# A change to a kernel

A Trainium2 kernel in raw Bass. Each change is traced through the code before it is run; then its result is given, and at the end why.

## The inputs

From the reference program:

~~~python
kernel_name = 'mk_xattn_ffn_d1_seqx_r8_43a415'
~~~

The reference program's inputs, by name, type and shape:

~~~text
x: float32 [128, 64, 128]
ctx_1024: float32 [128, 64, 128]
L0_xattn_Wq: float32 [128, 128]
L0_xattn_bq: float32 [128]
L0_xattn_Wk: float32 [128, 128]
L0_xattn_bk: float32 [128]
L0_xattn_Wv: float32 [128, 128]
L0_xattn_bv: float32 [128]
L0_xattn_Wo: float32 [128, 128]
L0_xattn_bo: float32 [128]
L0_ffn_Wr: float32 [8, 128]
L0_ffn_br: float32 [8]
L0_ffn_W1: float32 [8, 512, 128]
L0_ffn_b1: float32 [8, 512]
L0_ffn_W2: float32 [8, 128, 512]
L0_ffn_b2: float32 [8, 128]
~~~

## The kernel

This version passes the check below. Parts that the changes do not touch are left out, as marked.

~~~python
import concourse.bass as bass
from concourse import mybir
from contextlib import ExitStack
import numpy as np
P = 128
D = 128
SEQ = 64
BATCH = 128
TOK = BATCH * SEQ
NT = TOK // P
GT = 4
NG = NT // GT
GW = GT * P
H = 16
DK = D // H
HP = H // 2
E = 8
F = 512
FC = F // P
CAP = TOK + P
NB = TOK // P + E
PADS = NB - TOK // P
ROWS = E * CAP + PADS * P
KR = 4
ST = 4 * GT
NS = NT // ST
RR = 8
RW = 2 * D + 4
ID = 2 * D
EPS = 1e-5
SCALE = float(1.0 / np.sqrt(np.float32(DK)))
C_ID, C_TRI, C_ONE, C_OB, C_JM, C_PREF, C_BASE, C_LIM, C_BLK, C_EPS, C_END = np.cumsum(
# ... lines 33 to 55 left out
    def __init__(self, it, r, ring):
        self.it, self.r, self.ring = it, r, ring
        self.n = it * ring + r
    def back(self, k):
        q, r = divmod(self.r - k, self.ring)
        return Step(self.it + q if q else self.it, r, self.ring)
def need(eng, sem, value):
    if not isinstance(value, int) or value > 0:
        eng.wait_ge(sem, value)
def steps(eng, first, last, ring, body, peel=0, tail=0):
    lo = -(-max(first, peel) // ring)
    hi = (last - tail) // ring
    for n in range(first, lo * ring):
        body(Step(n // ring, n % ring, ring))
    if hi - lo > 1:
        with eng.Fori(lo, hi) as it:
            for r in range(ring):
                body(Step(it, r, ring))
    else:
        hi = lo
    for n in range(hi * ring, last):
        body(Step(n // ring, n % ring, ring))
def build(nc, x, ctxT, wq, wk, wv, wo, bq, bk, bv, bo, wr, br, w1, b1, w2, b2, con, pad, ids, out):
    f32, i32 = mybir.dt.float32, mybir.dt.int32
    ALU, ACT, AX = mybir.AluOpType, mybir.ActivationFunctionType, mybir.AxisListType
    x_v = x.rearrange("(t p) d -> p t d", p=P)
    rows = nc.dram_tensor("rows", (ROWS, RW), f32).ap()
    ctx = ExitStack()
    with ctx:
        def sb(name, *shape, dt=f32):
            return ctx.enter_context(nc.sbuf_tensor(name, list(shape), dt))
        def sem(name):
            return ctx.enter_context(nc.semaphore(name))
        def sems(name, n):
            return [sem(f"{name}{i}") for i in range(n)]
        X = sb("X", P, NT, D)
        BIG = sb("BIG", P, 3 * TOK)
        QT = BIG[:, 0:TOK]
        KT = BIG[:, TOK:2 * TOK]
        V = BIG[:, 2 * TOK:3 * TOK]
        C = sb("C", P, C_END)
        ident, tri, ones = C[:, C_ID:C_ID + P], C[:, C_TRI:C_TRI + P], C[:, C_ONE:C_ONE + P]
        WQ, WK, WV, WO = (sb(n, P, D) for n in ("WQ", "WK", "WV", "WO"))
        BV, BO = sb("BV", P, D), sb("BO", P, D)
        BQK = sb("BQK", P, 2)
        WR, BR = sb("WR", P, E), sb("BR", P, E)
        STAT = sb("STAT", P, GT, 6)
        MS = sb("MS", P, 4, GT)
        MV = sb("MV", P, 2, 2, GT)
        SD = sb("SD", P, 2, GT)
        RSTD = sb("RSTD", P, GT)
        QS = sb("QS", P, KR, P)
        KJ = sb("KJ", P, KR, 2, 4, SEQ)
        KM = sb("KM", P, KR, 2, H, SEQ)
        SB = sb("SB", P, 2, H * SEQ)
        MX = sb("MX", P, 2, H)
        PT = sb("PT", P, 2, HP, P)
        XN = SB[:].rearrange("p r (t d) -> p (r t) d", d=D)[:, 0:2 * GT, :].rearrange("p (r t) d -> p r t d", r=2)
        XNT = SB[:, 1, :].rearrange("p (r w) -> p r w", r=2)
        CT = PT[:, 0].rearrange("p (r a) d -> p r (a d)", r=2)
        VP = sb("VP", P, 2, 2, HP, 32)
        RD = sb("RD", P, P)
        OT = sb("OT", P, 2, P)
        def big(at, *shape):
            n = int(np.prod(shape))
            v = BIG[:, at:at + n]
            if len(shape) == 2:
                v = v.rearrange("p (a b) -> p a b", a=shape[0])
            if len(shape) == 3:
                v = v.rearrange("p (a b c) -> p a b c", a=shape[0], b=shape[1])
            return v, at + n
        at = 0
        RG, at = big(at, NT, RW)
        X1T, at = big(at, ST * P)
        STAT2, at = big(at, ST, 6)
        MS2, at = big(at, 4, ST)
        MV2, at = big(at, 1, 2, ST)
        SD2, at = big(at, 1, ST)
        RSTD2, at = big(at, ST)
        LG, at = big(at, ST, E)
        TOP, at = big(at, ST)
        HOT, at = big(at, ST + 1, E)
        PREF, at = big(at, ST, E)
        BASE, at = big(at, E)
        POS, at = big(at, ST + 1, E)
        DEST, at = big(at, ST)
        PADR, at = big(at, RW)
        CMP, at = big(at, NB * E)
        TE, at = big(at, 6, E)
        TB, at = big(at, 4, NB)
        B1, at = big(at, E, FC)
        B2, at = big(at, E, D)
        RT, at = big(at, RR, RW)
        XT, at = big(at, 2, P)
        km = KM[:].rearrange("p r b h k -> p (r b h k)")
        W2 = km[:, E * F:2 * E * F].rearrange("p (e c d) -> p e c d", e=E, c=FC)
        HT = SB[:, 0, :].rearrange("p (r f) -> p r f", r=2)
        YO = SB[:, 1, :].rearrange("p (r d) -> p r d", r=RR)
        W1S = PT[:].rearrange("p r a b -> p (r a b)").rearrange("p (r f) -> p r f", r=4)
        assert at <= 3 * TOK
        IDS = sb("IDS", P, NT, dt=i32)
        DESTI = sb("DESTI", P, NS, ST, dt=i32)
        TABI = sb("TABI", 1, 2, NB, dt=i32)
        CNTI = sb("CNTI", 1, E, dt=i32)
        PS = ctx.enter_context(nc.psum_tensor("PS", [P, 8 * 512], f32))
        def bank(k, n=1):
            return PS[:, 512 * k:512 * (k + n)]
        con_in, con2_in, w2_in = sem("con_in"), sem("con2_in"), sem("w2_in")
        x_in, ct_in = sems("x_in", 2), sems("ct_in", 2)
        stat_done, mv_done, sd_done, rstd_done, xn_done = (sem(n) for n in ("stat_done", "mv_done", "sd_done", "rstd_done", "xn_done"))
# ... lines 166 to 174 left out
        wo_done, x1_done = sem("wo_done"), sem("x1_done")
        half_done, gap_done, half2, gap2 = (sem(n) for n in ("half_done", "gap_done", "half2", "gap2"))
        stat2, mv2, sd2, rstd2, xn2 = (sem(n) for n in ("stat2", "mv2", "sd2", "rstd2", "xn2"))
        x1c_done, id_done, xt2_done, x1t_ready = (sem(n) for n in ("x1c_done", "id_done", "xt2_done", "x1t_ready"))
        lg_done, lg_ready, top_done, eq_done, pref_done, best_done, hot_done = (
            sem(n) for n in ("lg_done", "lg_ready", "top_done", "eq_done", "pref_done", "best_done", "hot_done"))
        rank_done, base_first, pos_done, posm_done, dest_done, desti_done = (
# ... lines 182 to 184 left out
        padr_in, pads_out, pad_out = sem("padr_in"), sem("pads_out"), sem("pad_out")
        cnt_ready, tab_step, tab_ready = sem("cnt_ready"), sem("tab_step"), sem("tab_ready")
        rt_in, w1_in, y_out = sems("rt_in", RR), sems("w1_in", 4), sems("y_out", RR)
        w1_all = sem("w1_all")
        bx_done, bxt_ready, h_done, hb_done, h_ready = (sem(n) for n in ("bx_done", "bxt_ready", "h_done", "hb_done", "h_ready"))
        y_done, yx_done, yo_ready = sem("y_done"), sem("yx_done"), sem("yo_ready")
        block = ctx.enter_context(nc.Block())
        @block.sync
        def _(sp):
            for dst, src in ((C[:], con), (WQ[:], wq), (WK[:], wk), (WV[:], wv), (BQK[:, 0:1], bq),
                             (BQK[:, 1:2], bk), (WO[:], wo), (BV[:], bv), (BO[:], bo), (WR[:], wr),
                             (BR[:], br), (IDS[:], ids)):
                sp.dma_start(dst, src).then_inc(con_in, 16)
            def load_group(s):
                def go(before):
                    if before:
                        sp.wait_ge(stat_done, s.n - 1)
                    sp.dma_start(X[:, bass.ds(s.n * GT, GT), :], x_v[:, bass.ds(s.n * GT, GT), :]).then_inc(x_in[s.r], 16)
                    if before:
                        sp.wait_ge(v_done, s.n - 1)
                        sp.wait_ge(k_done, s.n - 1)
                    sp.dma_start(CT[:, s.r, :], ctxT[:, bass.ds(s.n * GW, GW)]).then_inc(ct_in[s.r], 16)
                go(not isinstance(s.n, int) or s.n >= 2)
            steps(sp, 0, NG, 2, load_group, peel=2)
            sp.wait_ge(q_kept, NG)
            sp.wait_ge(zeroed, 2)
            def spread(s):
                need(sp, s_done, s.n - KR + 1)
                sp.dma_start(QS[:, s.r, :], QT[:, bass.ds(s.n * P, P)]).then_inc(qs_in[s.r], 16)
                sp.wait_ge(kj_done, s.n + 1)
                for g in range(4):
                    r = slice(32 * g, 32 * g + 32)
                    sp.dma_start(KM[r, s.r, :, 4 * g:4 * g + 4, :], KJ[r, s.r]).then_inc(km_in[s.r], 16)
            steps(sp, 0, NT, KR, spread, peel=4)
            sp.wait_ge(s_done, NT)
            sp.dma_start(km[:, 0:E * F], w1).then_inc(w1_all, 16)
            sp.dma_start(W2, w2).then_inc(w2_in, 16)
            sp.wait_ge(vp_done, NT)
            for r in range(KR):
                sp.wait_ge(qs_in[r], 16 * (NT // KR))
            sp.dma_start(PADR[:], pad).then_inc(padr_in, 16)
            sp.dma_start(B1[:], b1).then_inc(w2_in, 16)
            sp.dma_start(B2[:], b2).then_inc(w2_in, 16)
            sp.wait_ge(padr_in, 16)
            for k in range(PADS):
                sp.dma_start(rows[E * CAP + k * P:E * CAP + (k + 1) * P, :], PADR[:]).then_inc(pads_out, 16)
            sp.wait_ge(cnt_ready, 1)
            for e in range(E // 2):
                end = sp.value_load(CNTI[0:1, e:e + 1], min_val=0, max_val=ROWS - P)
                sp.dma_start(rows[bass.ds(end, P), :], PADR[:]).then_inc(pads_out, 16)
            sp.wait_ge(tab_ready, 1)
            sp.wait_ge(w1_all, 16)
            sp.wait_ge(pads_out, 16 * (PADS + E))
            sp.wait_ge(routed, 16 * NT)
            def load_block(s):
                whole = not isinstance(s.n, int)
                if whole or s.n < NB:
                    row = sp.value_load(TABI[0:1, 0, bass.ds(s.n, 1)], min_val=0, max_val=ROWS - P)
                    need(sp, y_out[s.r], 16 * s.it)
                    sp.dma_start(RT[:, s.r, :], rows[bass.ds(row, P), :]).then_inc(rt_in[s.r], 16)
                if whole or s.n >= 3:
                    b = s.back(3)
                    ex = sp.value_load(TABI[0:1, 1, bass.ds(b.n, 1)], min_val=0, max_val=E - 1)
                    need(sp, h_done, b.n - 3)
                    sp.dma_start(W1S[:, b.r % 4, :], km[:, bass.ds(ex * F, F)]).then_inc(w1_in[b.r % 4], 16)
            steps(sp, 0, NB + 3, RR, load_block, peel=RR, tail=3)
        @block.gpsimd
        def _(pool):
            nc.gpsimd.memset(KM[:], 0.0).then_inc(zeroed, 1)
            nc.gpsimd.memset(VP[:], 0.0).then_inc(zeroed, 1)
            pool.wait_ge(bo_ready, 1)
            def add_bias(s):
                pool.wait_ge(xn_done, s.n + 1)
                g = X[:, bass.ds(s.n * GT, GT), :]
                nc.gpsimd.tensor_tensor(g, g, BO[:].unsqueeze(1).to_broadcast([P, GT, D]), ALU.add).then_inc(xb_done, 1)
            steps(pool, 0, NG, 2, add_bias)
            jmask = C[:, C_JM:C_JM + 4 * SEQ].rearrange("p (j k) -> p j k", j=4)
            pool.wait_ge(k_kept, NG)
            pool.wait_ge(v_kept, NG)
            pool.wait_ge(zeroed, 2)
            def masks(s):
                whole = not isinstance(s.n, int)
                if whole or s.n < NT:
                    need(pool, km_in[s.r], 64 * s.it)
                    for b in range(2):
                        k = KT[:, bass.ds(s.n * P + SEQ * b, SEQ)].unsqueeze(1).to_broadcast([P, 4, SEQ])
                        last = nc.gpsimd.tensor_tensor(KJ[:, s.r, b], k, jmask, ALU.mult)
                    last.then_inc(kj_done, 1)
                if whole or s.n >= 3:
                    t = s.back(3)
                    need(pool, od_done, t.n - 1)
                    for z in range(2):
                        dst = VP[:, t.r % 2].rearrange("p b (c z) m -> p (b c) z m", z=2)[:, :, z, 16 * z:16 * z + 16].rearrange("p g (r w) -> p g r w", w=DK)
                        v = V[:, bass.ds(t.n * P, P)].rearrange("p (g z w) -> p g z w", z=2, w=DK)[:, :, z, :].unsqueeze(2).to_broadcast([P, 8, 2, DK])
                        own = C[:, C_OB:C_OB + 16].rearrange("p (r w) -> p r w", w=DK).unsqueeze(1).to_broadcast([P, 8, 2, DK])
                        last = nc.gpsimd.tensor_tensor(dst, v, own, ALU.mult)
                    last.then_inc(vp_done, 1)
            steps(pool, 0, NT + 3, KR, masks, peel=8, tail=3)
            last_row, last_token = pool.to_reg(ROWS - 1), pool.to_reg(TOK - 1)
            pool.wait_ge(x1_done, NT)
            for r in range(KR):
                pool.wait_ge(qs_in[r], 16 * (NT // KR))
            nc.gpsimd.tensor_copy(RG[:, :, ID:ID + 1].bitcast(i32), IDS[:].unsqueeze(2)).then_inc(id_done, 1)
            pool.wait_ge(id_done, 1)
            def route(s):
                pool.wait_ge(dest_done, s.n + 1)
                nc.gpsimd.tensor_copy(DESTI[:, s.r, :], DEST[:]).then_inc(desti_done, 1)
                pool.wait_ge(desti_done, s.n + 1)
                pool.wait_ge(x1c_done, s.n + 1)
                pool.sem_inc(sent, 1)
                for t in range(ST):
                    at = s.n * ST + t
                    nc.gpsimd.indirect_dma_start(
                        out=rows, out_offset=bass.IndirectOffsetOnAxis(ap=DESTI[:, s.r, t:t + 1], axis=0),
                        in_=RG[:, bass.ds(at, 1), :].rearrange("p a w -> p (a w)"), in_offset=None,
                        bounds_check=last_row, oob_is_err=False).then_inc(routed, 16)
            steps(pool, 0, NS, NS, route)
            def home(s):
                pool.wait_ge(yo_ready, s.n + 1)
                pool.sem_inc(sent, 1)
                nc.gpsimd.indirect_dma_start(
                    out=out, out_offset=bass.IndirectOffsetOnAxis(ap=RT[:, s.r, ID:ID + 1].bitcast(i32), axis=0),
                    in_=YO[:, s.r, :], in_offset=None, bounds_check=last_token, oob_is_err=False).then_inc(y_out[s.r], 16)
            steps(pool, 0, NB, RR, home)
            for r in range(RR):
                pool.wait_ge(y_out[r], 16 * (NB // RR))
        @block.scalar
        def _(act):
            act.wait_ge(con_in, 16 * 12)
            def root(s, dst, src, mv, sd, rstd):
                need(act, rstd, s.n + 1 - s.ring)
                act.wait_ge(mv, s.n + 1)
                nc.scalar.activation(dst[:, s.r, :], src[:, s.r, 1, :], ACT.Sqrt, bias=C[:, C_EPS:C_EPS + 1]).then_inc(sd, 1)
            def keep(t):
                whole = not isinstance(t.n, int)
                if whole or t.n < NG:
                    root(t, SD, MV, mv_done, sd_done, rstd_done)
                if not whole and t.n < 1:
                    return
                s = t.back(1)
                act.wait_ge(xt_done, s.n + 1)
                need(act, q_done, s.n - 1)
                nc.scalar.copy(XNT[:, s.r, :], bank(s.r)).then_inc(xnt_ready, 1)
                act.wait_ge(k_done, s.n + 1)
                nc.scalar.activation(KT[:, bass.ds(s.n * GW, GW)], bank(4 + s.r), ACT.Identity, bias=BQK[:, 1:2]).then_inc(k_kept, 1)
                act.wait_ge(q_done, s.n + 1)
                nc.scalar.activation(QT[:, bass.ds(s.n * GW, GW)], bank(2 + s.r), ACT.Identity, bias=BQK[:, 0:1]).then_inc(q_kept, 1)
            steps(act, 0, NG + 1, 2, keep, peel=4, tail=1)
            def softmax(s):
                if isinstance(s.n, int) and s.n >= NT:
                    pass
                else:
                    act.wait_ge(sub_done, s.n + 1)
                    nc.scalar.activation(SB[:, s.r, :], SB[:, s.r, :], ACT.Exp, scale=SCALE).then_inc(exp_done, 1)
                if isinstance(s.n, int) and s.n < 1:
                    return
                b = s.back(1)
                act.wait_ge(pt_done, b.n + 1)
                need(act, od_done, b.n - 1)
                nc.scalar.copy(PT[:, b.r].rearrange("p a b -> p (a b)"), bank(4, 2)).then_inc(pt_ready, 1)
            steps(act, 0, NT + 1, 2, softmax, peel=4, tail=1)
            act.wait_ge(x1_done, NT)
            for r in range(KR):
                act.wait_ge(qs_in[r], 16 * (NT // KR))
            def stage3(s):
                root(s, SD2, MV2, mv2, sd2, rstd2)
                nc.scalar.copy(RG[:, bass.ds(s.n * ST, ST), D:2 * D], X[:, bass.ds(s.n * ST, ST), :]).then_inc(x1c_done, 1)
                need(act, lg_done, s.n)
                for j in range(4):
                    act.wait_ge(xt2_done, s.n * 4 + j + 1)
                    nc.scalar.copy(X1T[:, j * GW:(j + 1) * GW], bank(j)).then_inc(x1t_ready, 1)
            steps(act, 0, NS, 1, stage3, peel=1)
            def ffn(s):
                if not (isinstance(s.n, int) and s.n >= NB):
                    act.wait_ge(bx_done, s.n + 1)
                    need(act, h_done, s.n - 1)
                    nc.scalar.copy(XT[:, s.r % 2, :], bank(s.r % 2)[:, 0:P]).then_inc(bxt_ready, 1)
                if isinstance(s.n, int) and s.n < 1:
                    return
                b = s.back(1)
                act.wait_ge(hb_done, b.n + 1)
                nc.scalar.activation(HT[:, b.r % 2, :], HT[:, b.r % 2, :], ACT.Relu).then_inc(h_ready, 1)
            act.wait_ge(padr_in, 16)
            act.wait_ge(cnt_ready, 1)
            for e in range(E // 2, E):
                end = act.value_load(CNTI[0:1, e:e + 1], min_val=0, max_val=ROWS - P)
                act.dma_start(rows[bass.ds(end, P), :], PADR[:]).then_inc(pads_out, 16)
            act.wait_ge(lg_done, NS)
            steps(act, 0, NB + 1, 4, ffn, peel=4, tail=1)
        @block.vector
        def _(dve):
            dve.wait_ge(con_in, 16 * 12)
            dve.wait_ge(bo_mm, 1)
            nc.vector.tensor_tensor(BO[:], bank(0)[:, 0:D], BO[:], ALU.add).then_inc(bo_ready, 1)
            def moments(src, s, tiles, bufs, stat, half, gap, mv, done):
                n = s.n
                st, ms, mvs, _ = bufs
                need(dve, half, n)
                need(dve, mv, n)
                for t in range(tiles):
                    last = nc.vector.bn_stats(st[:, t, :], src(t))
                last.then_inc(stat, 1)
                dve.wait_ge(stat, n + 1)
                m0, m1, v0, v1 = (st[:, :, k] for k in (1, 4, 2, 5))
                nc.vector.tensor_tensor(ms[:, 0, :], m0, m1, ALU.add)
                nc.vector.tensor_tensor(ms[:, 1, :], v0, v1, ALU.add)
                nc.vector.tensor_tensor(ms[:, 2, :], m0, m1, ALU.subtract).then_inc(half, 1)
                dve.wait_ge(half, n + 1)
                need(dve, done, n + 1 - s.ring)
                nc.vector.tensor_scalar(mvs[:, s.r, 0, :], ms[:, 0, :], 0.5, None, ALU.mult)
                nc.vector.scalar_tensor_tensor(ms[:, 3, :], ms[:, 2, :], 0.25, ms[:, 2, :], ALU.mult, ALU.mult).then_inc(gap, 1)
                dve.wait_ge(gap, n + 1)
                nc.vector.scalar_tensor_tensor(mvs[:, s.r, 1, :], ms[:, 1, :], 1.0 / D, ms[:, 3, :], ALU.mult, ALU.add).then_inc(mv, 1)
            def normalise(src, dst, s, tiles, bufs, root, sd, rstd, done):
                n = s.n
                _, _, mvs, inv = bufs
                need(dve, done, n)
                dve.wait_ge(sd, n + 1)
                nc.vector.reciprocal(inv[:], root[:, s.r, :]).then_inc(rstd, 1)
                dve.wait_ge(rstd, n + 1)
                for t in range(tiles):
                    last = nc.vector.tensor_scalar(dst(t), src(t), mvs[:, s.r, 0, t:t + 1], inv[:, t:t + 1], ALU.subtract, ALU.mult)
                last.then_inc(done, 1)
            def stage1(s):
                whole = not isinstance(s.n, int)
                if whole or s.n < NG:
                    dve.wait_ge(x_in[s.r], 16 * (s.it + 1))
                    xg = X[:, bass.ds(s.n * GT, GT), :]
                    moments(lambda t: xg[:, t, :], s, GT, (STAT, MS, MV, RSTD), stat_done, half_done, gap_done, mv_done, xn_done)
                if whole or 1 <= s.n < NG + 1:
                    b = s.back(1)
                    need(dve, xt_done, b.n - 1)
                    xb = X[:, bass.ds(b.n * GT, GT), :]
                    normalise(lambda t: xb[:, t, :], lambda t: XN[:, b.r, t, :], b, GT, (STAT, MS, MV, RSTD), SD, sd_done, rstd_done, xn_done)
                if not whole and s.n < 2:
                    return
                b = s.back(2)
                dve.wait_ge(v_done, b.n + 1)
                nc.vector.tensor_copy(V[:, bass.ds(b.n * GW, GW)], bank(6 + b.r)).then_inc(v_kept, 1)
            steps(dve, 0, NG + 2, 2, stage1, peel=4, tail=2)
            def stage2(s):
                whole = not isinstance(s.n, int)
                if whole or s.n < NT:
# ... lines 428 to 433 left out
                    nc.vector.tensor_tensor(SB[:, s.r].rearrange("p (h k) -> p h k", h=H), sc,
                                            MX[:, s.r, :].unsqueeze(2).to_broadcast([P, H, SEQ]), ALU.subtract).then_inc(sub_done, 1)
                if whole or s.n >= 3:
                    b = s.back(3)
                    dve.wait_ge(wo_done, b.n + 1)
                    xt = X[:, bass.ds(b.n, 1), :].rearrange("p a d -> p (a d)")
                    nc.vector.tensor_tensor(xt, bank(6 + b.r)[:, 256:384], xt, ALU.add).then_inc(x1_done, 1)
                if whole or 2 <= s.n < NT + 2:
                    b = s.back(2)
                    need(dve, ot_ready, b.n)
                    dve.wait_ge(od_done, b.n + 1)
                    nc.vector.reciprocal(RD[:], bank(6 + b.r)[:, 128:256]).then_inc(rd_done, 1)
                    dve.wait_ge(rd_done, b.n + 1)
                    need(dve, wo_done, b.n - 1)
                    nc.vector.tensor_tensor(OT[:, b.r, :], bank(6 + b.r)[:, 0:128], RD[:], ALU.mult).then_inc(ot_ready, 1)
            dve.wait_ge(xb_done, NG)
            steps(dve, 0, NT + 3, 2, stage2, peel=4, tail=3)
# ... lines 451 to 455 left out
            nc.vector.tensor_copy(BASE[:], C[:, C_BASE:C_BASE + E]).then_inc(base_carry, 1)
            def stage3(s):
                whole = not isinstance(s.n, int)
                bufs = (STAT2, MS2, MV2, RSTD2)
                if whole or s.n < NS:
                    xg = X[:, bass.ds(s.n * ST, ST), :]
                    moments(lambda t: xg[:, t, :], s, ST, bufs, stat2, half2, gap2, mv2, xn2)
                b = s.back(1)
                if whole or s.n >= 1:
                    need(dve, dest_done, b.n)
                    need(dve, desti_done, b.n)
                    dve.wait_ge(lg_done, b.n + 1)
                    nc.vector.tensor_tensor(LG[:], bank(5)[:, 0:ST * E].rearrange("p (t e) -> p t e", e=E),
                                            BR[:].unsqueeze(1).to_broadcast([P, ST, E]), ALU.add).then_inc(lg_ready, 1)
                    dve.wait_ge(lg_ready, b.n + 1)
                    nc.vector.tensor_reduce(TOP[:], LG[:], axis=AX.X, op=ALU.max).then_inc(top_done, 1)
                    dve.wait_ge(top_done, b.n + 1)
                    nc.vector.tensor_tensor(PREF[:], LG[:], TOP[:].unsqueeze(2).to_broadcast([P, ST, E]), ALU.is_ge).then_inc(eq_done, 1)
                    dve.wait_ge(eq_done, b.n + 1)
                    nc.vector.tensor_tensor(LG[:], PREF[:], C[:, C_PREF:C_PREF + E].unsqueeze(1).to_broadcast([P, ST, E]), ALU.mult).then_inc(pref_done, 1)
                    dve.wait_ge(pref_done, b.n + 1)
                    nc.vector.tensor_reduce(TOP[:], LG[:], axis=AX.X, op=ALU.max).then_inc(best_done, 1)
                    dve.wait_ge(best_done, b.n + 1)
                    need(dve, rank_done, b.n)
                    nc.vector.tensor_tensor(HOT[:, 0:ST, :], LG[:], TOP[:].unsqueeze(2).to_broadcast([P, ST, E]), ALU.is_ge).then_inc(hot_done, 1)
                if whole or s.n < NS:
                    xg = X[:, bass.ds(s.n * ST, ST), :]
                    rg = RG[:, bass.ds(s.n * ST, ST), :]
                    normalise(lambda t: xg[:, t, :], lambda t: rg[:, t, 0:D], s, ST, bufs, SD2, sd2, rstd2, xn2)
                if whole or s.n >= 1:
                    dve.wait_ge(rank_done, b.n + 1)
                    dve.wait_ge(base_carry, b.n + 1)
                    dve.wait_ge(hot_done, b.n + 1)
                    nc.vector.tensor_tensor(POS[:], bank(4)[:, 0:(ST + 1) * E].rearrange("p (t e) -> p t e", e=E),
                                            BASE[:].unsqueeze(1).to_broadcast([P, ST + 1, E]), ALU.add).then_inc(pos_done, 1)
                    dve.wait_ge(pos_done, b.n + 1)
                    nc.vector.tensor_copy(BASE[:], POS[:, ST, :]).then_inc(base_carry, 1)
                    nc.vector.tensor_tensor(LG[:], POS[:, 0:ST, :], HOT[:, 0:ST, :], ALU.mult).then_inc(posm_done, 1)
                    dve.wait_ge(posm_done, b.n + 1)
                    nc.vector.tensor_reduce(DEST[:], LG[:], axis=AX.X, op=ALU.add).then_inc(dest_done, 1)
# ... lines 496 to 499 left out
            def link(ins):
                made[0] += 1
                ins.then_inc(tab_step, 1)
                dve.wait_ge(tab_step, made[0])
            def row(k):
                return TE[0:1, k, :]
# ... lines 506 to 525 left out
            link(nc.vector.tensor_scalar(TB[0:1, 2, :], TB[0:1, 0, :], float(E - 1), None, ALU.min))
            nc.vector.tensor_copy(TABI[:, 1, :], TB[0:1, 2, :]).then_inc(tab_ready, 1)
            dve.wait_ge(w2_in, 48)
            dve.wait_ge(tab_ready, 1)
            def ffn(s):
                whole = not isinstance(s.n, int)
                if whole or s.n < NB:
                    ex = dve.value_load(TABI[0:1, 1, bass.ds(s.n, 1)], min_val=0, max_val=E - 1)
                    dve.wait_ge(h_done, s.n + 1)
                    need(dve, y_done, s.n - 1)
                    nc.vector.tensor_tensor(HT[:, s.r % 2, :].rearrange("p (c t) -> p c t", c=FC),
                                            bank(2 + s.r % 2).rearrange("p (c t) -> p c t", c=FC),
                                            B1[:, bass.ds(ex, 1), :].rearrange("p a c -> p (a c)").unsqueeze(2).to_broadcast([P, FC, P]),
                                            ALU.add).then_inc(hb_done, 1)
                if whole or s.n >= 1:
                    b = s.back(1)
                    exb = dve.value_load(TABI[0:1, 1, bass.ds(b.n, 1)], min_val=0, max_val=E - 1)
                    need(dve, y_out[b.r], 16 * b.it)
                    dve.wait_ge(y_done, b.n + 1)
                    nc.vector.tensor_tensor(YO[:, b.r, :], bank(4 + b.r % 2)[:, 0:D],
                                            B2[:, bass.ds(exb, 1), :].rearrange("p a c -> p (a c)"), ALU.add).then_inc(yx_done, 1)
                    dve.wait_ge(yx_done, b.n + 1)
                    nc.vector.tensor_tensor(YO[:, b.r, :], YO[:, b.r, :], RT[:, b.r, D:2 * D], ALU.add).then_inc(yo_ready, 1)
            steps(dve, 0, NB + 1, RR, ffn, peel=RR, tail=1)
        @block.tensor
        def _(pe):
            pe.wait_ge(con_in, 16 * 12)
            nc.tensor.matmul(bank(0)[:, 0:D], BV[:], WO[:], start=True, stop=True).then_inc(bo_mm, 1)
            pe.wait_ge(bo_ready, 1)
            def stage1(s):
                whole = not isinstance(s.n, int)
                pe.wait_ge(xn_done, s.n + 1)
                need(pe, xnt_ready, s.n - 1)
                for t in range(GT):
                    last = nc.tensor.transpose(bank(s.r)[:, t * P:(t + 1) * P], XN[:, s.r, t, :], ident)
                last.then_inc(xt_done, 1)
                pe.wait_ge(ct_in[s.r], 16 * (s.it + 1))
                need(pe, k_kept, s.n - 1)
                nc.tensor.matmul(bank(4 + s.r), WK[:], CT[:, s.r, :], start=True, stop=True).then_inc(k_done, 1)
                need(pe, v_kept, s.n - 1)
                for b in range(2 * GT):
                    for r in range(2):
                        h = slice(SEQ * r, SEQ * r + SEQ)
                        last = nc.tensor.matmul(bank(6 + s.r)[h, b * SEQ:(b + 1) * SEQ], CT[:, s.r, b * SEQ:(b + 1) * SEQ],
                                                WV[:, h], start=True, stop=True)
                last.then_inc(v_done, 1)
                pe.wait_ge(xnt_ready, s.n + 1)
                need(pe, q_kept, s.n - 1)
                nc.tensor.matmul(bank(2 + s.r), WQ[:], XNT[:, s.r, :], start=True, stop=True).then_inc(q_done, 1)
# ... lines 575 to 622 left out
            def stage3(s):
                whole = not isinstance(s.n, int)
                if whole or s.n >= 1:
                    b = s.back(1)
                    pe.wait_ge(hot_done, b.n + 1)
                    need(pe, pos_done, b.n)
                    sums = bank(4)[:, 0:(ST + 1) * E]
                    nc.tensor.matmul(sums, tri, HOT[:].rearrange("p t e -> p (t e)"), start=True, stop=False)
                    for t in range(ST):
                        last = nc.tensor.matmul(sums[:, (t + 1) * E:].rearrange("p (t e) -> p t e", e=E), ones,
                                                HOT[:, t:t + 1, :].to_broadcast([P, ST - t, E]), start=False, stop=t == ST - 1)
                    last.then_inc(rank_done, 1)
                if whole or s.n < NS:
                    pe.wait_ge(xn2, s.n + 1)
                    for j in range(4):
                        need(pe, x1t_ready, s.n * 4 - 3 + j)
                        for t in range(GT):
                            last = nc.tensor.transpose(bank(j)[:, t * P:(t + 1) * P], RG[:, s.n * ST + j * GT + t, 0:D], ident)
                        last.then_inc(xt2_done, 1)
                    need(pe, lg_ready, s.n)
                    for t in range(ST):
                        if t % GT == 0:
                            pe.wait_ge(x1t_ready, s.n * 4 + t // GT + 1)
                        last = nc.tensor.matmul(bank(5)[:, t * E:(t + 1) * E], X1T[:, t * P:(t + 1) * P], WR[:], start=True, stop=True)
                    last.then_inc(lg_done, 1)
            steps(pe, 0, NS + 1, NS, stage3)
            pe.wait_ge(w2_in, 48)
            pe.wait_ge(tab_ready, 1)
            def transpose_rows(s):
                whole = not isinstance(s.n, int)
                pe.wait_ge(rt_in[s.r], 16 * (s.it + 1))
                need(pe, bxt_ready, s.n - 1)
                nc.tensor.transpose(bank(s.r % 2)[:, 0:P], RT[:, s.r, 0:D], ident).then_inc(bx_done, 1)
            def ffn(s):
                whole = not isinstance(s.n, int)
                if whole or s.n < NB:
                    transpose_rows(s)
                if whole or 1 <= s.n < NB + 1:
                    b = s.back(1)
                    pe.wait_ge(bxt_ready, b.n + 1)
                    pe.wait_ge(w1_in[b.r % 4], 16 * (2 * b.it + b.r // 4 + 1))
                    need(pe, hb_done, b.n - 1)
                    for c in range(FC):
                        last = nc.tensor.matmul(bank(2 + b.r % 2)[:, c * P:(c + 1) * P], W1S[:, b.r % 4, c * P:(c + 1) * P],
                                                XT[:, b.r % 2, :], start=True, stop=True)
                    last.then_inc(h_done, 1)
                if whole or s.n >= 2:
                    b = s.back(2)
                    ex = pe.value_load(TABI[0:1, 1, bass.ds(b.n, 1)], min_val=0, max_val=E - 1)
                    pe.wait_ge(h_ready, b.n + 1)
                    need(pe, yx_done, b.n - 1)
                    for c in range(FC):
                        w = W2[:, bass.ds(ex, 1), c, :].rearrange("p a d -> p (a d)")
                        last = nc.tensor.matmul(bank(4 + b.r % 2)[:, 0:D], HT[:, b.r % 2, c * P:(c + 1) * P], w,
                                                start=c == 0, stop=c == FC - 1)
                    last.then_inc(y_done, 1)
            steps(pe, 0, NB + 2, RR, ffn, peel=RR, tail=2)
def kernel(x, ctx_1024, L0_xattn_Wq, L0_xattn_bq, L0_xattn_Wk, L0_xattn_bk, L0_xattn_Wv, L0_xattn_bv,
# ... lines 681 to 683 left out
    def lay(a):
        return np.ascontiguousarray(a)
# ... lines 686 to 703 left out
    args = [nc.dram_tensor("in_" + k, a.shape, mybir.dt.from_np(a.dtype), kind="ExternalInput").ap()
            for k, a in arrays.items()]
    out = nc.dram_tensor("out", (TOK, D), mybir.dt.float32, kind="ExternalOutput").ap()
# ... lines 707 to 710 left out
~~~

## The check

Each version is built for the chip and then run in the instruction-level simulator with its race detector on. The run must end, and the outputs must be finite and agree with the reference within bounds. A version can fail by a data race, a semaphore race, a deadlock, NaN or inf, wrong values, a read of memory that it has not written, or a refusal by the build. The simulator fills memory that was never written with NaN and refuses most reads of bytes that still belong to an earlier tile. The race detector takes semaphore waits and drains, with what follows from them, as order. Queue order serves between TensorE's matmuls and transposes, except in the row-tile case below; on another engine it does not order a compute instruction's write after an earlier compute instruction's read, whatever the distance. It also counts as data races, when nothing orders them, two engines on one PSUM bank and 32-partition quadrant, reads included; two matmuls from different row tiles of one tiling mode into one bank and quadrant; and two Pool instructions in which different Q7 cores both read or both write the same 16 partitions, the cores being counted from each operand's start partition. A wait on an engine's compute instruction covers its earlier compute instructions. Most reads of SBUF or PSUM bytes last written under another tensor's name are refused, padding included.

## Change 1, to the kernel above

~~~diff
--- before.py
+++ after.py
@@ -25,8 +25,8 @@
 ST = 4 * GT
 NS = NT // ST
 RR = 8
-RW = 2 * D + 4
-ID = 2 * D
+ID, MU, RS = D, D + 1, D + 2
+RW = D + 4
 EPS = 1e-5
 SCALE = float(1.0 / np.sqrt(np.float32(DK)))
 C_ID, C_TRI, C_ONE, C_OB, C_JM, C_PREF, C_BASE, C_LIM, C_BLK, C_EPS, C_END = np.cumsum(
@@ -88,7 +88,7 @@
             return ctx.enter_context(nc.semaphore(name))
         def sems(name, n):
             return [sem(f"{name}{i}") for i in range(n)]
-        X = sb("X", P, NT, D)
+        X = sb("X", P, NT, RW)
         BIG = sb("BIG", P, 3 * TOK)
         QT = BIG[:, 0:TOK]
         KT = BIG[:, TOK:2 * TOK]
@@ -125,13 +125,12 @@
                 v = v.rearrange("p (a b c) -> p a b c", a=shape[0], b=shape[1])
             return v, at + n
         at = 0
-        RG, at = big(at, NT, RW)
+        X1N, at = big(at, ST, D)
         X1T, at = big(at, ST * P)
         STAT2, at = big(at, ST, 6)
         MS2, at = big(at, 4, ST)
-        MV2, at = big(at, 1, 2, ST)
-        SD2, at = big(at, 1, ST)
-        RSTD2, at = big(at, ST)
+        VAR2, at = big(at, ST)
+        SD2, at = big(at, ST)
         LG, at = big(at, ST, E)
         TOP, at = big(at, ST)
         HOT, at = big(at, ST + 1, E)
@@ -146,6 +145,7 @@
         B1, at = big(at, E, FC)
         B2, at = big(at, E, D)
         RT, at = big(at, RR, RW)
+        RN, at = big(at, 4, P)
         XT, at = big(at, 2, P)
         km = KM[:].rearrange("p r b h k -> p (r b h k)")
         W2 = km[:, E * F:2 * E * F].rearrange("p (e c d) -> p e c d", e=E, c=FC)
@@ -175,7 +175,7 @@
         wo_done, x1_done = sem("wo_done"), sem("x1_done")
         half_done, gap_done, half2, gap2 = (sem(n) for n in ("half_done", "gap_done", "half2", "gap2"))
         stat2, mv2, sd2, rstd2, xn2 = (sem(n) for n in ("stat2", "mv2", "sd2", "rstd2", "xn2"))
-        x1c_done, id_done, xt2_done, x1t_ready = (sem(n) for n in ("x1c_done", "id_done", "xt2_done", "x1t_ready"))
+        id_done, xt2_done, x1t_ready = (sem(n) for n in ("id_done", "xt2_done", "x1t_ready"))
         lg_done, lg_ready, top_done, eq_done, pref_done, best_done, hot_done = (
             sem(n) for n in ("lg_done", "lg_ready", "top_done", "eq_done", "pref_done", "best_done", "hot_done"))
         rank_done, base_first, pos_done, posm_done, dest_done, desti_done = (
@@ -185,7 +185,7 @@
         padr_in, pads_out, pad_out = sem("padr_in"), sem("pads_out"), sem("pad_out")
         cnt_ready, tab_step, tab_ready = sem("cnt_ready"), sem("tab_step"), sem("tab_ready")
         rt_in, w1_in, y_out = sems("rt_in", RR), sems("w1_in", 4), sems("y_out", RR)
-        w1_all = sem("w1_all")
+        w1_all, rn_done = sem("w1_all"), sem("rn_done")
         bx_done, bxt_ready, h_done, hb_done, h_ready = (sem(n) for n in ("bx_done", "bxt_ready", "h_done", "hb_done", "h_ready"))
         y_done, yx_done, yo_ready = sem("y_done"), sem("yx_done"), sem("yo_ready")
         block = ctx.enter_context(nc.Block())
@@ -199,7 +199,7 @@
                 def go(before):
                     if before:
                         sp.wait_ge(stat_done, s.n - 1)
-                    sp.dma_start(X[:, bass.ds(s.n * GT, GT), :], x_v[:, bass.ds(s.n * GT, GT), :]).then_inc(x_in[s.r], 16)
+                    sp.dma_start(X[:, bass.ds(s.n * GT, GT), 0:D], x_v[:, bass.ds(s.n * GT, GT), :]).then_inc(x_in[s.r], 16)
                     if before:
                         sp.wait_ge(v_done, s.n - 1)
                         sp.wait_ge(k_done, s.n - 1)
@@ -233,7 +233,6 @@
                 end = sp.value_load(CNTI[0:1, e:e + 1], min_val=0, max_val=ROWS - P)
                 sp.dma_start(rows[bass.ds(end, P), :], PADR[:]).then_inc(pads_out, 16)
             sp.wait_ge(tab_ready, 1)
-            sp.wait_ge(w1_all, 16)
             sp.wait_ge(pads_out, 16 * (PADS + E))
             sp.wait_ge(routed, 16 * NT)
             def load_block(s):
@@ -242,12 +241,7 @@
                     row = sp.value_load(TABI[0:1, 0, bass.ds(s.n, 1)], min_val=0, max_val=ROWS - P)
                     need(sp, y_out[s.r], 16 * s.it)
                     sp.dma_start(RT[:, s.r, :], rows[bass.ds(row, P), :]).then_inc(rt_in[s.r], 16)
-                if whole or s.n >= 3:
-                    b = s.back(3)
-                    ex = sp.value_load(TABI[0:1, 1, bass.ds(b.n, 1)], min_val=0, max_val=E - 1)
-                    need(sp, h_done, b.n - 3)
-                    sp.dma_start(W1S[:, b.r % 4, :], km[:, bass.ds(ex * F, F)]).then_inc(w1_in[b.r % 4], 16)
-            steps(sp, 0, NB + 3, RR, load_block, peel=RR, tail=3)
+            steps(sp, 0, NB, RR, load_block, peel=RR)
         @block.gpsimd
         def _(pool):
             nc.gpsimd.memset(KM[:], 0.0).then_inc(zeroed, 1)
@@ -255,7 +249,7 @@
             pool.wait_ge(bo_ready, 1)
             def add_bias(s):
                 pool.wait_ge(xn_done, s.n + 1)
-                g = X[:, bass.ds(s.n * GT, GT), :]
+                g = X[:, bass.ds(s.n * GT, GT), 0:D]
                 nc.gpsimd.tensor_tensor(g, g, BO[:].unsqueeze(1).to_broadcast([P, GT, D]), ALU.add).then_inc(xb_done, 1)
             steps(pool, 0, NG, 2, add_bias)
             jmask = C[:, C_JM:C_JM + 4 * SEQ].rearrange("p (j k) -> p j k", j=4)
@@ -284,19 +278,18 @@
             pool.wait_ge(x1_done, NT)
             for r in range(KR):
                 pool.wait_ge(qs_in[r], 16 * (NT // KR))
-            nc.gpsimd.tensor_copy(RG[:, :, ID:ID + 1].bitcast(i32), IDS[:].unsqueeze(2)).then_inc(id_done, 1)
-            pool.wait_ge(id_done, 1)
+            nc.gpsimd.tensor_copy(X[:, :, ID:ID + 1].bitcast(i32), IDS[:].unsqueeze(2)).then_inc(id_done, 1)
+            nc.gpsimd.memset(X[:, :, RS + 1:RW], 0.0).then_inc(id_done, 1)
+            pool.wait_ge(id_done, 2)
             def route(s):
                 pool.wait_ge(dest_done, s.n + 1)
                 nc.gpsimd.tensor_copy(DESTI[:, s.r, :], DEST[:]).then_inc(desti_done, 1)
                 pool.wait_ge(desti_done, s.n + 1)
-                pool.wait_ge(x1c_done, s.n + 1)
                 pool.sem_inc(sent, 1)
                 for t in range(ST):
-                    at = s.n * ST + t
                     nc.gpsimd.indirect_dma_start(
                         out=rows, out_offset=bass.IndirectOffsetOnAxis(ap=DESTI[:, s.r, t:t + 1], axis=0),
-                        in_=RG[:, bass.ds(at, 1), :].rearrange("p a w -> p (a w)"), in_offset=None,
+                        in_=X[:, s.n * ST + t, :], in_offset=None,
                         bounds_check=last_row, oob_is_err=False).then_inc(routed, 16)
             steps(pool, 0, NS, NS, route)
             def home(s):
@@ -314,11 +307,11 @@
             def root(s, dst, src, mv, sd, rstd):
                 need(act, rstd, s.n + 1 - s.ring)
                 act.wait_ge(mv, s.n + 1)
-                nc.scalar.activation(dst[:, s.r, :], src[:, s.r, 1, :], ACT.Sqrt, bias=C[:, C_EPS:C_EPS + 1]).then_inc(sd, 1)
+                nc.scalar.activation(dst, src, ACT.Sqrt, bias=C[:, C_EPS:C_EPS + 1]).then_inc(sd, 1)
             def keep(t):
                 whole = not isinstance(t.n, int)
                 if whole or t.n < NG:
-                    root(t, SD, MV, mv_done, sd_done, rstd_done)
+                    root(t, SD[:, t.r, :], MV[:, t.r, 1, :], mv_done, sd_done, rstd_done)
                 if not whole and t.n < 1:
                     return
                 s = t.back(1)
@@ -347,30 +340,36 @@
             for r in range(KR):
                 act.wait_ge(qs_in[r], 16 * (NT // KR))
             def stage3(s):
-                root(s, SD2, MV2, mv2, sd2, rstd2)
-                nc.scalar.copy(RG[:, bass.ds(s.n * ST, ST), D:2 * D], X[:, bass.ds(s.n * ST, ST), :]).then_inc(x1c_done, 1)
+                root(s, SD2[:], VAR2[:], mv2, sd2, rstd2)
                 need(act, lg_done, s.n)
                 for j in range(4):
                     act.wait_ge(xt2_done, s.n * 4 + j + 1)
                     nc.scalar.copy(X1T[:, j * GW:(j + 1) * GW], bank(j)).then_inc(x1t_ready, 1)
             steps(act, 0, NS, 1, stage3, peel=1)
-            def ffn(s):
-                if not (isinstance(s.n, int) and s.n >= NB):
-                    act.wait_ge(bx_done, s.n + 1)
-                    need(act, h_done, s.n - 1)
-                    nc.scalar.copy(XT[:, s.r % 2, :], bank(s.r % 2)[:, 0:P]).then_inc(bxt_ready, 1)
-                if isinstance(s.n, int) and s.n < 1:
-                    return
-                b = s.back(1)
-                act.wait_ge(hb_done, b.n + 1)
-                nc.scalar.activation(HT[:, b.r % 2, :], HT[:, b.r % 2, :], ACT.Relu).then_inc(h_ready, 1)
             act.wait_ge(padr_in, 16)
             act.wait_ge(cnt_ready, 1)
             for e in range(E // 2, E):
                 end = act.value_load(CNTI[0:1, e:e + 1], min_val=0, max_val=ROWS - P)
                 act.dma_start(rows[bass.ds(end, P), :], PADR[:]).then_inc(pads_out, 16)
             act.wait_ge(lg_done, NS)
-            steps(act, 0, NB + 1, 4, ffn, peel=4, tail=1)
+            act.wait_ge(w1_all, 16)
+            act.wait_ge(tab_ready, 1)
+            def ffn(s):
+                whole = not isinstance(s.n, int)
+                if whole or s.n < NB:
+                    ex = act.value_load(TABI[0:1, 1, bass.ds(s.n, 1)], min_val=0, max_val=E - 1)
+                    need(act, h_done, s.n - 3)
+                    act.dma_start(W1S[:, s.r % 4, :], km[:, bass.ds(ex * F, F)]).then_inc(w1_in[s.r % 4], 16)
+                if whole or 1 <= s.n < NB + 1:
+                    b = s.back(1)
+                    act.wait_ge(bx_done, b.n + 1)
+                    need(act, h_done, b.n - 1)
+                    nc.scalar.copy(XT[:, b.r % 2, :], bank(b.r % 2)[:, 0:P]).then_inc(bxt_ready, 1)
+                if whole or s.n >= 2:
+                    b = s.back(2)
+                    act.wait_ge(hb_done, b.n + 1)
+                    nc.scalar.activation(HT[:, b.r % 2, :], HT[:, b.r % 2, :], ACT.Relu).then_inc(h_ready, 1)
+            steps(act, 0, NB + 2, RR, ffn, peel=RR, tail=2)
         @block.vector
         def _(dve):
             dve.wait_ge(con_in, 16 * 12)
@@ -378,7 +377,7 @@
             nc.vector.tensor_tensor(BO[:], bank(0)[:, 0:D], BO[:], ALU.add).then_inc(bo_ready, 1)
             def moments(src, s, tiles, bufs, stat, half, gap, mv, done):
                 n = s.n
-                st, ms, mvs, _ = bufs
+                st, ms, mean, var = bufs
                 need(dve, half, n)
                 need(dve, mv, n)
                 for t in range(tiles):
@@ -391,31 +390,30 @@
                 nc.vector.tensor_tensor(ms[:, 2, :], m0, m1, ALU.subtract).then_inc(half, 1)
                 dve.wait_ge(half, n + 1)
                 need(dve, done, n + 1 - s.ring)
-                nc.vector.tensor_scalar(mvs[:, s.r, 0, :], ms[:, 0, :], 0.5, None, ALU.mult)
+                nc.vector.tensor_scalar(mean, ms[:, 0, :], 0.5, None, ALU.mult)
                 nc.vector.scalar_tensor_tensor(ms[:, 3, :], ms[:, 2, :], 0.25, ms[:, 2, :], ALU.mult, ALU.mult).then_inc(gap, 1)
                 dve.wait_ge(gap, n + 1)
-                nc.vector.scalar_tensor_tensor(mvs[:, s.r, 1, :], ms[:, 1, :], 1.0 / D, ms[:, 3, :], ALU.mult, ALU.add).then_inc(mv, 1)
-            def normalise(src, dst, s, tiles, bufs, root, sd, rstd, done):
+                nc.vector.scalar_tensor_tensor(var, ms[:, 1, :], 1.0 / D, ms[:, 3, :], ALU.mult, ALU.add).then_inc(mv, 1)
+            def normalise(src, dst, s, tiles, mean, inv, root, sd, rstd, done):
                 n = s.n
-                _, _, mvs, inv = bufs
                 need(dve, done, n)
                 dve.wait_ge(sd, n + 1)
-                nc.vector.reciprocal(inv[:], root[:, s.r, :]).then_inc(rstd, 1)
+                nc.vector.reciprocal(inv, root).then_inc(rstd, 1)
                 dve.wait_ge(rstd, n + 1)
                 for t in range(tiles):
-                    last = nc.vector.tensor_scalar(dst(t), src(t), mvs[:, s.r, 0, t:t + 1], inv[:, t:t + 1], ALU.subtract, ALU.mult)
+                    last = nc.vector.tensor_scalar(dst(t), src(t), mean[:, t:t + 1], inv[:, t:t + 1], ALU.subtract, ALU.mult)
                 last.then_inc(done, 1)
             def stage1(s):
                 whole = not isinstance(s.n, int)
                 if whole or s.n < NG:
                     dve.wait_ge(x_in[s.r], 16 * (s.it + 1))
-                    xg = X[:, bass.ds(s.n * GT, GT), :]
-                    moments(lambda t: xg[:, t, :], s, GT, (STAT, MS, MV, RSTD), stat_done, half_done, gap_done, mv_done, xn_done)
+                    xg = X[:, bass.ds(s.n * GT, GT), 0:D]
+                    moments(lambda t: xg[:, t, :], s, GT, (STAT, MS, MV[:, s.r, 0, :], MV[:, s.r, 1, :]), stat_done, half_done, gap_done, mv_done, xn_done)
                 if whole or 1 <= s.n < NG + 1:
                     b = s.back(1)
                     need(dve, xt_done, b.n - 1)
-                    xb = X[:, bass.ds(b.n * GT, GT), :]
-                    normalise(lambda t: xb[:, t, :], lambda t: XN[:, b.r, t, :], b, GT, (STAT, MS, MV, RSTD), SD, sd_done, rstd_done, xn_done)
+                    xb = X[:, bass.ds(b.n * GT, GT), 0:D]
+                    normalise(lambda t: xb[:, t, :], lambda t: XN[:, b.r, t, :], b, GT, MV[:, b.r, 0, :], RSTD[:], SD[:, b.r, :], sd_done, rstd_done, xn_done)
                 if not whole and s.n < 2:
                     return
                 b = s.back(2)
@@ -436,7 +434,7 @@
                 if whole or s.n >= 3:
                     b = s.back(3)
                     dve.wait_ge(wo_done, b.n + 1)
-                    xt = X[:, bass.ds(b.n, 1), :].rearrange("p a d -> p (a d)")
+                    xt = X[:, bass.ds(b.n, 1), 0:D].rearrange("p a d -> p (a d)")
                     nc.vector.tensor_tensor(xt, bank(6 + b.r)[:, 256:384], xt, ALU.add).then_inc(x1_done, 1)
                 if whole or 2 <= s.n < NT + 2:
                     b = s.back(2)
@@ -456,10 +454,9 @@
             nc.vector.tensor_copy(BASE[:], C[:, C_BASE:C_BASE + E]).then_inc(base_carry, 1)
             def stage3(s):
                 whole = not isinstance(s.n, int)
-                bufs = (STAT2, MS2, MV2, RSTD2)
                 if whole or s.n < NS:
                     xg = X[:, bass.ds(s.n * ST, ST), :]
-                    moments(lambda t: xg[:, t, :], s, ST, bufs, stat2, half2, gap2, mv2, xn2)
+                    moments(lambda t: xg[:, t, 0:D], s, ST, (STAT2, MS2, xg[:, :, MU], VAR2[:]), stat2, half2, gap2, mv2, xn2)
                 b = s.back(1)
                 if whole or s.n >= 1:
                     need(dve, dest_done, b.n)
@@ -480,8 +477,8 @@
                     nc.vector.tensor_tensor(HOT[:, 0:ST, :], LG[:], TOP[:].unsqueeze(2).to_broadcast([P, ST, E]), ALU.is_ge).then_inc(hot_done, 1)
                 if whole or s.n < NS:
                     xg = X[:, bass.ds(s.n * ST, ST), :]
-                    rg = RG[:, bass.ds(s.n * ST, ST), :]
-                    normalise(lambda t: xg[:, t, :], lambda t: rg[:, t, 0:D], s, ST, bufs, SD2, sd2, rstd2, xn2)
+                    need(dve, xt2_done, 4 * s.n)
+                    normalise(lambda t: xg[:, t, 0:D], lambda t: X1N[:, t, :], s, ST, xg[:, :, MU], xg[:, :, RS], SD2[:], sd2, rstd2, xn2)
                 if whole or s.n >= 1:
                     dve.wait_ge(rank_done, b.n + 1)
                     dve.wait_ge(base_carry, b.n + 1)
@@ -530,23 +527,29 @@
             def ffn(s):
                 whole = not isinstance(s.n, int)
                 if whole or s.n < NB:
-                    ex = dve.value_load(TABI[0:1, 1, bass.ds(s.n, 1)], min_val=0, max_val=E - 1)
-                    dve.wait_ge(h_done, s.n + 1)
-                    need(dve, y_done, s.n - 1)
-                    nc.vector.tensor_tensor(HT[:, s.r % 2, :].rearrange("p (c t) -> p c t", c=FC),
-                                            bank(2 + s.r % 2).rearrange("p (c t) -> p c t", c=FC),
+                    need(dve, bx_done, s.n - 3)
+                    dve.wait_ge(rt_in[s.r], 16 * (s.it + 1))
+                    nc.vector.tensor_scalar(RN[:, s.r % 4, :], RT[:, s.r, 0:D], RT[:, s.r, MU:MU + 1], RT[:, s.r, RS:RS + 1],
+                                            ALU.subtract, ALU.mult).then_inc(rn_done, 1)
+                if whole or 2 <= s.n < NB + 2:
+                    b = s.back(2)
+                    ex = dve.value_load(TABI[0:1, 1, bass.ds(b.n, 1)], min_val=0, max_val=E - 1)
+                    dve.wait_ge(h_done, b.n + 1)
+                    need(dve, y_done, b.n - 1)
+                    nc.vector.tensor_tensor(HT[:, b.r % 2, :].rearrange("p (c t) -> p c t", c=FC),
+                                            bank(2 + b.r % 2).rearrange("p (c t) -> p c t", c=FC),
                                             B1[:, bass.ds(ex, 1), :].rearrange("p a c -> p (a c)").unsqueeze(2).to_broadcast([P, FC, P]),
                                             ALU.add).then_inc(hb_done, 1)
-                if whole or s.n >= 1:
-                    b = s.back(1)
+                if whole or s.n >= 3:
+                    b = s.back(3)
                     exb = dve.value_load(TABI[0:1, 1, bass.ds(b.n, 1)], min_val=0, max_val=E - 1)
                     need(dve, y_out[b.r], 16 * b.it)
                     dve.wait_ge(y_done, b.n + 1)
                     nc.vector.tensor_tensor(YO[:, b.r, :], bank(4 + b.r % 2)[:, 0:D],
                                             B2[:, bass.ds(exb, 1), :].rearrange("p a c -> p (a c)"), ALU.add).then_inc(yx_done, 1)
                     dve.wait_ge(yx_done, b.n + 1)
-                    nc.vector.tensor_tensor(YO[:, b.r, :], YO[:, b.r, :], RT[:, b.r, D:2 * D], ALU.add).then_inc(yo_ready, 1)
-            steps(dve, 0, NB + 1, RR, ffn, peel=RR, tail=1)
+                    nc.vector.tensor_tensor(YO[:, b.r, :], YO[:, b.r, :], RT[:, b.r, 0:D], ALU.add).then_inc(yo_ready, 1)
+            steps(dve, 0, NB + 3, RR, ffn, peel=RR, tail=3)
         @block.tensor
         def _(pe):
             pe.wait_ge(con_in, 16 * 12)
@@ -637,7 +640,7 @@
                     for j in range(4):
                         need(pe, x1t_ready, s.n * 4 - 3 + j)
                         for t in range(GT):
-                            last = nc.tensor.transpose(bank(j)[:, t * P:(t + 1) * P], RG[:, s.n * ST + j * GT + t, 0:D], ident)
+                            last = nc.tensor.transpose(bank(j)[:, t * P:(t + 1) * P], X1N[:, j * GT + t, :], ident)
                         last.then_inc(xt2_done, 1)
                     need(pe, lg_ready, s.n)
                     for t in range(ST):
@@ -650,9 +653,9 @@
             pe.wait_ge(tab_ready, 1)
             def transpose_rows(s):
                 whole = not isinstance(s.n, int)
-                pe.wait_ge(rt_in[s.r], 16 * (s.it + 1))
+                pe.wait_ge(rn_done, s.n + 1)
                 need(pe, bxt_ready, s.n - 1)
-                nc.tensor.transpose(bank(s.r % 2)[:, 0:P], RT[:, s.r, 0:D], ident).then_inc(bx_done, 1)
+                nc.tensor.transpose(bank(s.r % 2)[:, 0:P], RN[:, s.r % 4, :], ident).then_inc(bx_done, 1)
             def ffn(s):
                 whole = not isinstance(s.n, int)
                 if whole or s.n < NB:
~~~

### Trace

1. The diff, in order.
   - Row layout: `ID, MU, RS = 128, 129, 130`, `RW` 260 to 132. X becomes [P, 64, 132].
   - BIG: RG, MV2, RSTD2 go; X1N, VAR2, RN come; everything behind shifts down.
   - Semaphores: `x1c_done` goes, `rn_done` comes.
   - sp: X load into 0:D; the W1S loads leave, `w1_all` wait with them.
   - Pool: ids into X column 128, zeros into 131; scatter from X, without the `x1c_done` wait.
   - act: `root` takes views; the copy of X goes; `ffn` gains W1S loads, and shifts one trip.
   - DVE: `moments` and `normalise` take views; stage 3 writes MU, RS, X1N; `ffn` builds RN, and its other parts come later.
   - PE: transposes read X1N and RN.

2. Space. X grows by 64·4·4 = 1024 B. The printed tensors except C add up to about 201.8 KB (BIG 98304, X 33792, KM 32768, KJ, SB and PT 8192 each, VP 4096, the rest small), against about 212,800 B; about 11 KB is left for C. C's visible slices (three of 128, 16, 256, some of 8) are near 3 KB; the full constant line is left out. Inside BIG: X1N ends at 2048, X1T 4096, STAT2 4192, MS2 4256, VAR2 4272, SD2 4288, LG 4416, HOT 4568, POS 4840, PADR 4988, CMP 5564, TB 5900, B2 6956, RT 8012, RN 8524, XT 8780, well under 24576.

3. Do the shifted buffers overwrite live QT or KT? Most now lie in QT (0 to 8191), RN partly and XT wholly in KT. Readers of QT are the `spread` DMAs (`qs_in`); readers of KT are the Pool masks (`kj_done`). sp waits for all `qs_in` before PADR, B1 and B2, and waited `kj_done` in `spread`. act and Pool wait `x1_done` and `qs_in`. DVE's preamble to stage 3 is partly left out; its own `x1_done` work waits `wo_done`, behind attention that consumes the QS and KM tiles. Nothing printed opens a race.

4. X columns 128 to 131: who writes them before the scatter reads 132 columns? Pool writes 128 and 131 and waits `id_done` 2. DVE writes MU by `mean` in `moments`, RS by `reciprocal(inv, root)`. Route n waits `dest_done` n+1, which DVE increments for b = n in trip n+1, after both writes of trip n. The same wait covers X 0:D, also waited as `x1_done`. So the lost `x1c_done` guarded only the removed copy. Other X users shown now slice 0:D or read the MU and RS columns after DVE has written them, so NaN in fresh columns is not read.

5. Stage 3 statistics on one engine. The mean write precedes `gap`, and `dve.wait_ge(gap, n + 1)` covers it; RS is behind `rstd`. VAR2 is single: old MV2 had one slot indexed by `s.r`, so the ring is 1 and `need(dve, done, n)` holds VAR2 until trip n-1's normalise, which waited for act's Sqrt. SD2: act waits `rstd` n. Operands: `mean[:, t:t+1]` is [P,1] fp32 in SBUF at step 132, legal as a pointer scalar. In a Fori trip its offset is register-held. Whether the builder takes that in a scalar is not stated; the Trainium skill does not say.

6. X1N is one buffer for all groups. At n = 0 no wait; at n = 1 `need(dve, xt2_done, 4)`; at n = 3, 12. Each group increments `xt2_done` four times, so all its transposes have finished. Can this wait cycle? Before it, trip n already waits `lg_done` n for the earlier group, whose matmuls follow those transposes. No cycle.

7. Scatter and pad rows. rows and RT use RW = 132; `home` reads column 128 as the id. The `pad` array is built in left-out lines; the printed names RW and ID are what it can follow. With zeros in MU and RS a pad row would normalise to 0. Its exact contents are not decided here.

8. RN slots. DVE at n waits `bx_done` n-3, so T(n-4), slot n%4, is done; n = 4 waits 1. It waits `rt_in[s.r]` 16·(it+1): n = 8 gives 32 on slot 0. PE waits `rn_done` n+1. RT slot reuse: sp waits `y_out` 16·it, and home n follows `yo_ready`, after DVE's last read of RT. PE no longer reads RT. Closed.

9. W1S from act. Load n goes after `h_done` n-3: blocks up to n-4 have been multiplied, so slot n%4 is free. PE wants 16·(2·it + r//4 + 1): n = 12 gives 16·(2+1+1) = 64, the fourth load on slot 0. `w1_all` and `tab_ready` are waited by act first. PT's earlier readers are behind `x1_done`. Each load on a slot follows PE's wait on the previous one, so no shared-increment ambiguity. This matches the Trainium skill's DMA page, where only the full 16 means landed.

10. Deadlock in the new pipeline. Trip n: act does XT(n-1) needing `bx_done` n (PE trip n-1) and `h_done` n-2, then relu(n-2) needing `hb_done` n-1 (DVE trip n). DVE trip n needs `bx_done` n-3, `h_done` n-1 (PE trip n-1, fed by act trip n-1), `y_done` n-2 (PE trip n-1, fed by relu(n-3) in act trip n-1). PE trip n needs `rn_done` n+1 (head of DVE trip n), `bxt_ready` n (act trip n), `h_ready` n-1 (act trip n).
    First trips: RN0, T0; XT0, H0 in PE trip 1; hb0 in DVE trip 2; relu0 in act trip 2; Y0 in PE trip 2; YO0 in DVE trip 3. Every edge goes down in order PE n, act n, DVE n, PE n-1.
    Last trips: act 72 and 73 do XT71, relu70, relu71; DVE 72 to 74 do hb70, hb71 and YO69 to YO71. sp stops at 71. `hi` is 9 in all four loops.

11. Other buffers of the loop. XT waits `h_done` b.n-1, so H(b.n-2) is done; HT waits `y_done` b.n-1; banks 0/1 wait `bxt_ready` n-1, banks 2/3 `hb_done`, banks 4/5 `yx_done`, each on the bank two blocks old. PSUM bank separation, which the Trainium skill's PSUM page demands per bank and quadrant, holds.

12. Weighing. No printed line fails. The riskiest new access is the scatter straight from X with MU and RS in the row; `pool.wait_ge(dest_done, s.n + 1)` closes it, with `id_done` 2. The register-held pointer scalar and the unseen pad remain as small doubts. A pass is expected.

Verdict before the run: it passes the check (chance of passing: 82 in 100).

### Result

The version passed the check.

## Why change 1 passed

A near version read memory that it had not written, or went out of bounds:

~~~text
RuntimeError: Attempt to read data for sbuf tensor X (id: 6) accessed memory that's partially uninitialized
~~~

From that version to this one:

~~~diff
--- before.py
+++ after.py
@@ -280,5 +280,6 @@
                 pool.wait_ge(qs_in[r], 16 * (NT // KR))
             nc.gpsimd.tensor_copy(X[:, :, ID:ID + 1].bitcast(i32), IDS[:].unsqueeze(2)).then_inc(id_done, 1)
-            pool.wait_ge(id_done, 1)
+            nc.gpsimd.memset(X[:, :, RS + 1:RW], 0.0).then_inc(id_done, 1)
+            pool.wait_ge(id_done, 2)
             def route(s):
                 pool.wait_ge(dest_done, s.n + 1)
@@ -346,4 +347,10 @@
                     nc.scalar.copy(X1T[:, j * GW:(j + 1) * GW], bank(j)).then_inc(x1t_ready, 1)
             steps(act, 0, NS, 1, stage3, peel=1)
+            act.wait_ge(padr_in, 16)
+            act.wait_ge(cnt_ready, 1)
+            for e in range(E // 2, E):
+                end = act.value_load(CNTI[0:1, e:e + 1], min_val=0, max_val=ROWS - P)
+                act.dma_start(rows[bass.ds(end, P), :], PADR[:]).then_inc(pads_out, 16)
+            act.wait_ge(lg_done, NS)
             act.wait_ge(w1_all, 16)
             act.wait_ge(tab_ready, 1)
~~~

The easiest place to break was the scatter's new source, `in_=X[:, s.n * ST + t, :]`. It sends whole rows of `RW = D + 4` = 132 words, so every column of X needs a writer first. The x load and the attention updates fill 0:128. The id copy fills 128. DVE fills 129 through `mean` (`xg[:, :, MU]`) and 130 through `reciprocal(inv, root)`. Column 131 has one printed writer: `nc.gpsimd.memset(X[:, :, RS + 1:RW], 0.0).then_inc(id_done, 1)`. `pool.wait_ge(id_done, 2)` places both Pool writes before `route`, and `pool.wait_ge(dest_done, s.n + 1)` places both DVE writes before it.

The near version lacks that memset and waits for `id_done` 1, so column 131 stays unwritten in all 64 tiles. It also lacks act's four pad-row DMAs with their waits and the wait on `lg_done`; by the printed lines sp's wait on `pads_out` would then fall short, but none of those lines touches X, so they are not the fault that the message reports. The message says that data read for tensor X was partially uninitialized. It does not name the instruction; likely it is the first scatter, because the other printed reads of X take 0:D or a written column. The rule, from the check and the message, is that bytes never written may not be read by a DMA that sends whole rows, like this scatter. After the scatter the printed code only copies column 131, in the row load into RT, and computes nothing from it, so the zeros carry no data.

The removed `x1c_done` wait guarded only the deleted copy into RG; X itself is covered by `x1_done` and `dest_done`.

The trace in hindsight. The forecast was right. Step 4 decided it: it names the writer of each of columns 128 to 131 and the two waits ahead of the scatter, and step 12 calls that scatter the riskiest new access.



Step 7 left the pad rows open and step 2 left the size of C open, both on left-out lines; step 3 rested partly on DVE's unprinted preamble. The pass settles that the space suffices, that the pad rows and the shifted buffers give no fault under the checker, and that the builder takes the strided [P, 1] scalars of step 5 as the kernel uses them. It settles nothing about the chip.

To carry over. When a row that a DMA sends whole gains columns, list a writer for every column, padding included, and the wait that puts each write before the DMA.
